# A change to a kernel

A Trainium2 kernel in Tile for eight cores. Each change is traced through the code before it is run; then its result is given, and at the end why.

## The inputs

From the reference program:

~~~python
kernel_name = 'mk_adaln_d1_jaxref_r4_2e6611'
~~~

The reference program's inputs, by name, type and shape, before any split over the cores:

~~~text
L0_attn_x: bfloat16 [16, 512, 256]
L0_attn_qkv_w: bfloat16 [768, 256]
L0_attn_qkv_b: bfloat16 [768]
L0_attn_proj_w: bfloat16 [256, 256]
L0_attn_proj_b: bfloat16 [256]
L0_ffn_gate_kernel: bfloat16 [256, 16]
L0_ffn_gate_bias: bfloat16 [16]
L0_ffn_w_gate: bfloat16 [16, 256, 128]
L0_ffn_w_up: bfloat16 [16, 256, 128]
L0_ffn_w_down: bfloat16 [16, 128, 256]
L0_ffn_sw_gate: bfloat16 [256, 256]
L0_ffn_sw_up: bfloat16 [256, 256]
L0_ffn_sw_down: bfloat16 [256, 256]
L0_c: bfloat16 [16, 256]
L0_wmod: bfloat16 [256, 1536]
~~~

## The kernel

This version passes the check below.

~~~python
from collections import deque
import ml_dtypes
import numpy as np
import concourse.tile as tile
from concourse import bass, mybir
FP = mybir.dt.float32
BF = mybir.dt.bfloat16
AF = mybir.ActivationFunctionType
ALU = mybir.AluOpType
AX = mybir.AxisListType
C = 256
NB = 2
N = 512
H = 16
E = 16
Q = 256
EPS = 1e-5
CHUNKS = [(0, 0, 2), (0, 2, 2), (1, 0, 2), (1, 2, 2)]
REACH = 70.0
SLACK = 60.0
RATE = 2.3
WAIT = 2.5
BG = 4
def input_shard_spec():
    ax = ("core_a", "core_b", "hbm")
    return {"L0_attn_x": (ax, None, None), "L0_c": (ax, None)}
def _consts():
    p = np.arange(128)
    d = p % 16
    inv = 1.0 / (10000.0 ** ((d // 2) * 2 / 16.0))
    ang = np.arange(N)[None, :] * inv[:, None]
    cos = np.cos(ang)
    sin = np.sin(ang) * np.where(d % 2 == 0, -1.0, 1.0)[:, None]
    mask = np.stack([p % 32 < 16, p % 32 >= 16, p % 32 == 16, p % 32 == 0], 1).astype(np.float32)
    tri = np.zeros((4, 4), np.float32)
    for g in range(4):
        for j in range(4):
            tri[g, j] = 1.0 if j < g else 0.0
    tri = np.broadcast_to(tri.reshape(1, 16), (128, 16))
    tof = (p[:, None] % 16 // 8 == np.arange(2)[None, :]).astype(np.float32)
    off = (p % 8 + N).astype(np.float32)[:, None]
    z = np.zeros((128, 248))
    z[p, 120 + p // 16] = 1.0
    place = np.zeros((2, 128, 128))
    for kk in range(128):
        c, h = divmod(kk, 16)
        for o in range(2):
            place[o, kk, 16 * (h % 8) + c + 8 * o] = 1.0
    blk = p[:, None] // 16 == np.arange(8)[None, :]
    f32 = np.concatenate([mask, tri, tof, off], 1).astype(np.float32)
    bf = np.concatenate([cos, sin, np.eye(128), z, place[0], place[1], blk], 1).astype(ml_dtypes.bfloat16)
    return np.ascontiguousarray(f32), np.ascontiguousarray(bf)
class K:
    def __init__(self, tc, ins, outs):
        self.tc, self.nc, self.ins, self.outs = tc, tc.nc, ins, outs
    def load(self):
        nc, w, ins = self.nc, self.wp, self.ins
        f32c, bfc = _consts()
        cf = nc.inline_tensor(f32c, name="cf32")
        cb = nc.inline_tensor(bfc, name="cbf16")
        self.x = w.tile([128, NB, 4, C], BF, name="x")
        self.qw = self.sp.tile([128, 6, C], BF, name="qw")
        self.wm = self.sp.tile([128, 2, 1536], BF, name="wm")
        self.cb = w.tile([128, 2 * N + 640], BF, name="cbt")
        self.cf = w.tile([128, 23], FP, name="cft")
        self.c = self.sp.tile([2, C], BF, name="c")
        self.brow = self.sp.tile([10, 128], BF, name="brow")
        self.pw = self.sp.tile([128, 2, C], BF, name="pw")
        x = ins["L0_attn_x"]
        wm = ins["L0_wmod"].rearrange("(k p) n -> p k n", p=128)
        qw = ins["L0_attn_qkv_w"].rearrange("(t p) c -> p t c", p=128)
        warm = w.tile([128, 1], FP, name="warm")
        nc.vector.memset(warm[:], 0.0)
        nc.scalar.activation(warm[:], warm[:], AF.Exp)
        nc.sync.dma_start(out=self.x[:, 0], in_=x[0].rearrange("(t p) c -> p t c", p=128))
        nc.scalar.dma_start(out=self.c[:], in_=ins["L0_c"][:, :])
        nc.scalar.dma_start(out=self.cb[:, 2 * N:2 * N + 128], in_=cb[:, 2 * N:2 * N + 128])
        nc.sync.dma_start(out=self.wm[:, :, 0:512], in_=wm[:, :, 0:512])
        nc.scalar.dma_start(out=self.brow[0:6, :], in_=ins["L0_attn_qkv_b"].rearrange("(t p) -> t p", p=128))
        nc.sync.dma_start(out=self.qw[:], in_=qw)
        nc.scalar.dma_start(out=self.brow[6:8, :], in_=ins["L0_attn_proj_b"].rearrange("(t p) -> t p", p=128))
        nc.gpsimd.dma_start(out=self.cf[:], in_=cf[:, :])
        nc.gpsimd.dma_start(out=self.cb[:, 2 * N + 128:], in_=cb[:, 2 * N + 128:])
        nc.sync.dma_start(out=self.cb[:, 0:2 * N], in_=cb[:, 0:2 * N])
        nc.sync.dma_start(out=self.x[:, 1], in_=x[1].rearrange("(t p) c -> p t c", p=128))
        nc.sync.dma_start(out=self.wm[:, :, 512:1536], in_=wm[:, :, 512:1536])
        nc.sync.dma_start(out=self.pw[:], in_=ins["L0_attn_proj_w"].rearrange("(t p) c -> p t c", p=128))
        self.gk = w.tile([128, 2, E], BF, name="gk")
        nc.sync.dma_start(out=self.gk[:], in_=ins["L0_ffn_gate_kernel"].rearrange("(k p) e -> p k e", p=128))
        self.gbias = w.tile([128, E], BF, name="gbias")
        nc.sync.dma_start(out=self.gbias[:], in_=ins["L0_ffn_gate_bias"].rearrange("(o e) -> o e", o=1).to_broadcast([128, E]))
        self.wg = w.tile([128, 2, 18, 128], BF, name="wg")
        self.wu = w.tile([128, 2, 18, 128], BF, name="wu")
        self.wd = w.tile([128, 18, C], BF, name="wd")
        nc.sync.dma_start(out=self.wg[:, :, 16:18], in_=ins["L0_ffn_sw_gate"].rearrange("(k p) (s m) -> p k s m", p=128, s=2))
        nc.sync.dma_start(out=self.wu[:, :, 16:18], in_=ins["L0_ffn_sw_up"].rearrange("(k p) (s m) -> p k s m", p=128, s=2))
        nc.sync.dma_start(out=self.wd[:, 16:18], in_=ins["L0_ffn_sw_down"].rearrange("(s p) h -> p s h", p=128))
        for k in range(2):
            nc.sync.dma_start(out=self.wg[:, k, 0:16], in_=ins["L0_ffn_w_gate"][:, k * 128:(k + 1) * 128, :].rearrange("e p m -> p e m"))
            nc.sync.dma_start(out=self.wu[:, k, 0:16], in_=ins["L0_ffn_w_up"][:, k * 128:(k + 1) * 128, :].rearrange("e p m -> p e m"))
        nc.sync.dma_start(out=self.wd[:, 0:16], in_=ins["L0_ffn_w_down"].rearrange("e p h -> p e h"))
        self.cos = self.cb[:, 0:N]
        self.sin = self.cb[:, N:2 * N]
        self.ident = self.cb[:, 2 * N:2 * N + 128]
        self.par = self.cf[:, 0:2]
        self.one = self.cf[:, 2:4]
        self.tri = self.cf[:, 4:20]
        self.t_of = self.cf[:, 20:22]
        self.off = self.cf[:, 22:23]
        self.band = self.cb[:, 2 * N + 128:2 * N + 376]
        self.place = self.cb[:, 2 * N + 376:2 * N + 632].rearrange("p (o m) -> p o m", o=2)
        self.blk = self.cb[:, 2 * N + 632:2 * N + 640]
        self.half = w.tile([128, 4], FP, name="half")
        nc.vector.memset(self.half[:], -0.5)
    def psum(self, shape, dt, tag, name):
        tag = "gu" if tag == "m" else tag
        return self.pp.tile(shape, dt, name=name, tag=tag, bufs={"s": 4, "o": 1, "gu": 2, "y": 1}[tag])
    def modulation(self):
        nc, w = self.nc, self.wp
        th = self.sp.tile([2, C], FP, name="cth")
        cs = self.sp.tile([2, C], FP, name="cs")
        nc.scalar.activation(th[:], self.c[:], AF.Tanh, scale=0.5)
        nc.vector.scalar_tensor_tensor(th[:], th[:], 1.0, self.c[:], ALU.add, ALU.mult)
        nc.vector.tensor_scalar(cs[:], th[:], 0.5, None, ALU.mult)
        sp = self.sp.tile([2, 3, C], BF, name="csp")
        r = self.sp.tile([2, C], FP, name="csr")
        nc.vector.tensor_copy(sp[:, 0], cs[:])
        nc.vector.tensor_tensor(r[:], cs[:], sp[:, 0], ALU.subtract)
        nc.vector.tensor_copy(sp[:, 1], r[:])
        nc.vector.tensor_tensor(sp[:, 2], r[:], sp[:, 1], ALU.subtract)
        ps = self.psum([128, 2, 3, 2], BF, "m", "cT")
        for k in range(2):
            for s in range(3):
                nc.tensor.transpose(ps[:, k, s, :], sp[:, s, k * 128:(k + 1) * 128], self.ident[0:2, 0:2])
        cT = self.sp.tile([128, 2, 6], BF, name="cTs")
        nc.vector.tensor_copy(cT[:], ps[:].rearrange("p k s b -> p k (s b)"))
        self.mod = w.tile([128, 12, 2], FP, name="mod")
        for part, (lo, hi) in enumerate(((0, 4), (4, 12))):
            mp = self.psum([128, hi - lo, 6], FP, "m", "modp")
            for j in range(lo, hi):
                for k in range(2):
                    nc.tensor.matmul(mp[:, j - lo], lhsT=self.wm[:, k, j * 128:(j + 1) * 128], rhs=cT[:, k], start=(k == 0), stop=(k == 1))
            nc.vector.tensor_reduce(self.mod[:, lo:hi], mp[:].rearrange("p j (s b) -> p j b s", b=2), AX.X, ALU.add)
            if part == 0:
                nc.vector.tensor_scalar(self.mod[:, 2:4], self.mod[:, 2:4], 1.0, None, ALU.add)
        nc.vector.tensor_scalar(self.mod[:, 8:10], self.mod[:, 8:10], 1.0, None, ALU.add)
        self.gm = {}
        for nm, j in (("a", 4), ("b", 10)):
            sg = w.tile([128, 2, 2], FP, name="sg" + nm)
            ab = w.tile([128, 2, 2], FP, name="ab" + nm)
            g = w.tile([128, 2, 2], BF, name="g" + nm)
            m = self.mod[:, j:j + 2]
            nc.vector.tensor_scalar(sg[:], m, 0.0, 2.0, ALU.is_ge, ALU.mult)
            nc.vector.tensor_scalar(ab[:], m, -1.0, None, ALU.mult)
            nc.vector.tensor_tensor(ab[:], ab[:], m, ALU.max)
            nc.vector.tensor_scalar(ab[:], ab[:], 0.25, None, ALU.max)
            nc.vector.scalar_tensor_tensor(g[:], sg[:], -1.0, ab[:], ALU.add, ALU.mult)
            self.gm[nm] = g
    def bcast_gates(self):
        nc, w = self.nc, self.wp
        self.gbc = {}
        for nm in ("a", "b"):
            t = w.tile([128, NB, C], FP, name="gbc" + nm)
            for b in range(NB):
                ps = self.psum([128, C], FP, "m", "gbp")
                for k in range(2):
                    nc.tensor.matmul(ps[:, k * 128:(k + 1) * 128], lhsT=self.gm[nm][:, k, b:b + 1].to_broadcast([128, 128]), rhs=self.ident, start=(k == 0), stop=True, skip_group_check=True)
                nc.vector.tensor_copy(t[:, b], ps[:])
                yield
            self.gbc[nm] = t
        pwT = self.sp.tile([128, 2, C], BF, name="pwT")
        ps = self.psum([128, 2, C], BF, "m", "pwp")
        for t in range(2):
            for k in range(2):
                nc.tensor.transpose(ps[:, k, t * 128:(t + 1) * 128], self.pw[:, t, k * 128:(k + 1) * 128], self.ident)
        nc.vector.tensor_copy(pwT[:], ps[:])
        yield
        self.pwg = w.tile([128, NB, 2, C], BF, name="pwg")
        for b in range(NB):
            for k in range(2):
                nc.gpsimd.tensor_tensor(self.pwg[:, b, k], pwT[:, k], self.gbc["a"][:, b], ALU.mult)
        yield
        ps = self.psum([128, C], FP, "m", "pbp")
        for k in range(2):
            nc.tensor.matmul(ps[:], lhsT=self.bcol[:, 4 + k:5 + k].to_broadcast([128, 128]), rhs=pwT[:, k], start=(k == 0), stop=False, skip_group_check=True)
        for k in range(2):
            nc.tensor.matmul(ps[:, k * 128:(k + 1) * 128], lhsT=self.bcol[:, 6 + k:7 + k].to_broadcast([128, 128]), rhs=self.ident, start=False, stop=(k == 1), skip_group_check=True)
        self.xb = w.tile([128, NB, 4, C], FP, name="xb")
        bb = self.sp.tile([128, NB, C], FP, name="bb")
        for b in range(NB):
            nc.vector.tensor_tensor(bb[:, b], ps[:], self.gbc["a"][:, b], ALU.mult)
        yield
        for b in range(NB):
            for t in range(4):
                nc.gpsimd.tensor_tensor(self.xb[:, b, t], self.x[:, b, t], bb[:, b], ALU.add)
                yield
    def weights(self):
        nc, w = self.nc, self.wp
        bs = self.sp.tile([12, 128], BF, name="bsw")
        nc.vector.tensor_copy(bs[0:8], self.brow[0:8])
        ps = self.psum([128, 8], BF, "m", "bp")
        nc.tensor.transpose(ps[:], bs[0:8], self.ident[0:8, 0:8])
        self.bcol = w.tile([128, 8], BF, name="bcol")
        nc.vector.tensor_copy(self.bcol[:], ps[:])
        sw = self.sp.tile([4, 128], BF, name="bsw2")
        sv = sw[:].rearrange("a (i two) -> a i two", two=2)
        bv = self.brow[0:4].rearrange("a (i two) -> a i two", two=2)
        nc.vector.tensor_copy(sv[:, :, 0], bv[:, :, 1])
        nc.vector.tensor_copy(sv[:, :, 1], bv[:, :, 0])
        ps2 = self.psum([128, 4], BF, "m", "bp2")
        nc.tensor.transpose(ps2[:], sw[:], self.ident[0:4, 0:4])
        self.bq = w.tile([128, 2, 4], FP, name="bq")
        nc.vector.tensor_copy(self.bq[:, 0], ps[:, 0:4])
        nc.vector.tensor_copy(self.bq[:, 1], ps2[:])
        self.wT = self.sp.tile([128, 2, 768], BF, name="wT")
        self.wR = self.sp.tile([128, 2, 512], BF, name="wR")
        for k in range(2):
            p = self.psum([128, 768], BF, "s", "wtp")
            for t in range(6):
                nc.tensor.transpose(p[:, t * 128:(t + 1) * 128], self.qw[:, t, k * 128:(k + 1) * 128], self.ident)
            nc.vector.tensor_copy(self.wT[:, k], p[:])
            src = self.wT[:, k, 0:512].rearrange("p (i two) -> p i two", two=2)
            dst = self.wR[:, k].rearrange("p (i two) -> p i two", two=2)
            nc.scalar.copy(dst[:, :, 0], src[:, :, 1])
            nc.scalar.copy(dst[:, :, 1], src[:, :, 0])
        nc.gpsimd.tensor_scalar(self.wd[:, 16:18], self.wd[:, 16:18], 0.5, None, ALU.mult)
        self.gb5 = w.tile([128, E], FP, name="gb5")
        nc.vector.tensor_scalar(self.gb5[:], self.gbias[:], 0.5, None, ALU.add)
    def ln_tiles(self, src, n, tag):
        nc, r = self.nc, self.rp
        st = r.tile([128, n, 6], FP, name="st" + tag)
        mv = r.tile([128, n, 2], FP, name="mv" + tag)
        ve = r.tile([128, n], FP, name="ve" + tag)
        rs = r.tile([128, n], FP, name="rs" + tag)
        for i in range(n):
            nc.vector.bn_stats(st[:, i], src(i))
        for i in range(n):
            nc.vector.bn_aggr(mv[:, i], st[:, i])
        nc.vector.tensor_scalar(ve[:], mv[:, :, 1], EPS, None, ALU.add)
        nc.gpsimd.tensor_tensor(rs[:], ve[:], self.half[:, 0:n], ALU.pow)
        return mv, rs
    def norm1(self, b):
        nc, r = self.nc, self.rp
        mv, rs = self.ln_tiles(lambda i: self.x[:, b, i], 4, "1")
        xh = r.tile([128, 4, C], BF, name="xh")
        for i in range(4):
            nc.vector.tensor_scalar(xh[:, i], self.x[:, b, i], mv[:, i, 0:1], rs[:, i:i + 1], ALU.subtract, ALU.mult)
        return xh
    def qkv(self, b, xh, ramp):
        nc, r = self.nc, self.rp
        big = "s" if ramp else "gu"
        hT = r.tile([128, 2, N], BF, name="hT")
        for k in range(2):
            ps = self.psum([128, N], BF, big, "htp")
            for i in range(4):
                nc.tensor.transpose(ps[:, i * 128:(i + 1) * 128], xh[:, i, k * 128:(k + 1) * 128], self.ident)
            if ramp:
                nc.scalar.activation(hT[:, k], ps[:], AF.Identity, scale=self.mod[:, 2 + k, b:b + 1], bias=self.mod[:, k, b:b + 1])
            else:
                nc.vector.tensor_scalar(hT[:, k], ps[:], self.mod[:, 2 + k, b:b + 1], self.mod[:, k, b:b + 1], ALU.mult, ALU.add)
        yield
        kp, qp, kk = self.kp[b], self.qp[b], self.kk
        va = self.va[b]
        nc.gpsimd.memset(va[:, :, :, 16:17], 1.0)
        qc, sqq = {}, {}
        def rope(t, dst, comp, sq, is_k):
            pa = self.psum([128, N], FP, big, "qa")
            pb = self.psum([128, N], FP, big, "qb")
            for k in range(2):
                nc.tensor.matmul(pa[:], lhsT=self.wT[:, k, t * 128:(t + 1) * 128], rhs=hT[:, k], start=(k == 0), stop=(k == 1))
            for k in range(2):
                nc.tensor.matmul(pb[:], lhsT=self.wR[:, k, t * 128:(t + 1) * 128], rhs=hT[:, k], start=(k == 0), stop=(k == 1))
            t1 = r.tile([128, N], FP, name="t1")
            t2 = r.tile([128, N], FP, name="t2")
            nc.vector.scalar_tensor_tensor(t1[:], pa[:], self.bq[:, 0, t:t + 1], self.cos, ALU.add, ALU.mult)
            nc.vector.scalar_tensor_tensor(t2[:], pb[:], self.bq[:, 1, t:t + 1], self.sin, ALU.add, ALU.mult)
            yield
            nc.gpsimd.tensor_tensor(comp, t1[:], t2[:], ALU.add)
            if ramp:
                nc.scalar.activation(sq, comp, AF.Square)
            else:
                yield
                nc.gpsimd.tensor_tensor(sq, comp, comp, ALU.mult)
            for par in range(2):
                if not is_k:
                    nc.vector.tensor_scalar(dst[:, par, t % 2], comp, self.par[:, par:par + 1], None, ALU.mult)
                elif ramp:
                    nc.scalar.activation(dst[:, par, t % 2], comp, AF.Identity, scale=self.par[:, par:par + 1], bias=self.one[:, par:par + 1])
                else:
                    nc.vector.tensor_scalar(dst[:, par, t % 2], comp, self.par[:, par:par + 1], self.one[:, par:par + 1], ALU.mult, ALU.add)
            yield
        def values():
            for i2 in range(2):
                p = self.psum([128, 2, C], FP, big, "vp")
                for i in range(2):
                    for k in range(2):
                        nc.tensor.matmul(p[:, i], lhsT=hT[:, k, (i2 * 2 + i) * 128:(i2 * 2 + i + 1) * 128], rhs=self.wT[:, k, 512:768], start=(k == 0 and i == 0), stop=(k == 1), skip_group_check=True)
                src = p[:].rearrange("p i (h d) -> p i h d", d=16)
                if ramp:
                    nc.scalar.copy(va[:, i2 * 2:i2 * 2 + 2, :, 0:16], src)
                else:
                    nc.vector.tensor_copy(va[:, i2 * 2:i2 * 2 + 2, :, 0:16], src)
                yield
        for ts in ([0], [1]) if ramp else ([0, 1],):
            for t in ts:
                yield from rope(2 + t, kp, kk[:, 1 + 2 * t], kk[:, 4 * t], True)
            nk = self.psum([128, 64], FP, "m", "nk")
            for t in ts:
                sq8 = kk[:, 4 * t].rearrange("p (n c) -> p c n", c=8)
                for c in range(8):
                    z = 120 - 16 * c - 8 * t
                    nc.tensor.matmul(nk[:], lhsT=self.band[:, z:z + 128], rhs=sq8[:, c], start=(t == ts[0] and c == 0), stop=(t == ts[-1] and c == 7))
            top = r.tile([128, 8], FP, name="top")
            ix = r.tile([128, 8], mybir.dt.uint16, name="ix")
            nc.vector.max(top[:], nk[:])
            nc.vector.max_index(ix[:], top[:], nk[:])
            tb = r.tile([128, 1], BF, name="tb")
            nc.vector.tensor_copy(tb[:], top[:, 4:5])
            ixt = r.tile([128, 2, 4], BF, name="ixt")
            nc.vector.tensor_tensor(ixt[:], ix[:, 0:4].unsqueeze(1).to_broadcast([128, 2, 4]), self.t_of.unsqueeze(2).to_broadcast([128, 2, 4]), ALU.mult)
            yield
            ip = self.psum([128, 2, 2], FP, "m", "ip")
            ixv = ixt[:].rearrange("p t (c o) -> p t c o", o=2)
            for o in range(2):
                nc.tensor.matmul(ip[:], lhsT=self.place[:, o], rhs=ixv[:, :, :, o], start=(o == 0), stop=(o == 1))
            iu = r.tile([128, 2, 4], mybir.dt.uint16, name="iu")
            nc.vector.tensor_scalar(iu[:].rearrange("p t (a c) -> p t a c", a=2), ip[:].unsqueeze(2).to_broadcast([128, 2, 2, 2]), 8.0, self.off, ALU.mult, ALU.add)
            kr = self.psum([128, 128], FP, "m", "kr")
            nc.tensor.matmul(kr[:], lhsT=tb[:].to_broadcast([128, 128]), rhs=self.ident, start=True, stop=True)
            kn = r.tile([128, H], FP, name="kn")
            nc.vector.tensor_reduce(kn[:], kr[:].rearrange("p (c h) -> p h c", c=8), AX.X, ALU.max)
            kt = {}
            for t in ts:
                kt[t] = r.tile([128, 36], BF, name=f"kt{t}")
                nc.gpsimd.indirect_copy(kt[t][:], kk[:, 2 * t:2 * t + 3].rearrange("p a n -> p (a n)"), iu[:, t, 0:3], i_know_this_is_slow=True)
            yield
            for t in ts:
                qc[t] = r.tile([128, N], BF, name="qc")
                sqq[t] = r.tile([128, N], BF, name="sqq")
                yield from rope(t, qp, qc[t][:], sqq[t][:], False)
            kb = {}
            for t in ts:
                kb[t] = r.tile([128, 8, 32], BF, name="kb")
                nc.vector.tensor_tensor(kb[t][:], kt[t][:, 0:32].unsqueeze(1).to_broadcast([128, 8, 32]), self.blk.unsqueeze(2).to_broadcast([128, 8, 32]), ALU.mult)
            yield
            nt_ = len(ts)
            mc = r.tile([128, 4, 8 * nt_], BF, name="mc", padded_shape=[128, 4, H])
            for u, t in enumerate(ts):
                for i2 in range(2):
                    p = self.psum([128, 2, 256], FP, big, "tp")
                    for i in range(2):
                        q0 = (2 * i2 + i) * 128
                        nc.tensor.matmul(p[:, i], lhsT=qc[t][:, q0:q0 + 128], rhs=kb[t][:].rearrange("p h i -> p (h i)"), start=(i == 0), stop=True, skip_group_check=True)
                    nc.vector.tensor_reduce(mc[:, 2 * i2:2 * i2 + 2, 8 * u:8 * u + 8], p[:].rearrange("p q (h i) -> p q h i", i=32), AX.X, ALU.max, negate=True)
                    yield
            nq = self.psum([128, 4, 8 * nt_], FP, "m", "nq")
            for i in range(4):
                for u, t in enumerate(ts):
                    nc.tensor.matmul(nq[:, i, 8 * u:8 * u + 8], lhsT=sqq[t][:, i * 128:(i + 1) * 128], rhs=self.blk, start=(i == 0 and u == 0), stop=True, skip_group_check=True)
            shp = [128, 4, 8 * nt_]
            d1 = r.tile(shp, FP, name="d1", padded_shape=[128, 4, H])
            d2 = r.tile(shp, FP, name="d2", padded_shape=[128, 4, H])
            fl = r.tile([128, 1], FP, name="fl")
            flb = r.tile([128, 1], BF, name="flb")
            nc.vector.tensor_scalar(d1[:], mc[:], -1.0, (REACH + SLACK) * 4.0, ALU.mult, ALU.add)
            nc.vector.scalar_tensor_tensor(d1[:], d1[:], 0.0, d1[:], ALU.max, ALU.mult)
            nc.vector.tensor_tensor(d2[:], nq[:], kn[:, 8 * ts[0]:8 * ts[-1] + 8].unsqueeze(1).to_broadcast(shp), ALU.mult)
            nc.vector.tensor_tensor(d2[:], d2[:], d1[:], ALU.is_gt)
            nc.vector.tensor_reduce(fl[:], d2[:], AX.XY, ALU.max)
            nc.vector.tensor_copy(flb[:], fl[:])
            yield
            fp = self.psum([1, 1], FP, "m", "fp")
            nc.tensor.matmul(fp[:], lhsT=flb[:], rhs=self.onec[:], start=True, stop=True)
            fi = r.tile([1, 1], mybir.dt.int32, name="fi")
            nc.vector.tensor_copy(fi[:], fp[:])
            yield
            if not ramp:
                yield
            ET = mybir.EngineType
            unsafe = nc.values_load(fi[0:1, 0:1], engines=(ET.PE, ET.DVE), min_val=0, max_val=128)
            with self.tc.If(unsafe > 0, preferred_fallthrough_block=False):
                for i in range(4):
                    for u, t in enumerate(ts):
                        for h in range(8):
                            j, par = h // 2, h % 2
                            p = self.psum([128, N], FP, big, "mx")
                            nc.tensor.matmul(p[:], lhsT=qp[32 * j:32 * j + 32, par, t, i * 128:(i + 1) * 128], rhs=kp[32 * j:32 * j + 32, par, t], start=True, stop=True)
                            nc.vector.tensor_reduce(mc[:, i, 8 * u + h:8 * u + h + 1], p[:], AX.X, ALU.max, negate=True)
                nc.vector.tensor_scalar(mc[:], mc[:], SLACK * 4.0, None, ALU.add)
            mp = self.psum([8 * nt_, 4, 128], BF, "m", "mp")
            for i in range(4):
                nc.tensor.transpose(mp[:, i], mc[:, i], self.ident)
            mT = r.tile([8 * nt_, N], BF, name="mT", bufs=1, padded_shape=[16, N])
            nc.vector.tensor_scalar(mT[:], mp[:].rearrange("a i n -> a (i n)"), SLACK * -4.0, None, ALU.add)
            for u, t in enumerate(ts):
                for par in range(2):
                    nc.sync.dma_start(out=qp[(16 if par == 0 else 0)::32, par, t], in_=mT[8 * u + par:8 * u + 8:2])
            yield
            if ts[0] == 0:
                yield from values()
    def attn_ticks(self, ci):
        nc, r = self.nc, self.mp
        b, t0, nt = CHUNKS[ci]
        qn, q0 = nt * 128, t0 * 128
        kp, qp = self.kp[b], self.qp[b]
        kn = 4 // nt
        for t in range(2):
            for par in range(2):
                hs = [8 * t + 2 * j + par for j in range(4)]
                pts = [r.tile([128, 4, qn], BF, name="P", bufs=8, padded_shape=[128, 4, Q]) for _ in hs]
                for k0 in range(0, 4, kn):
                    ss = [self.psum([128, kn, qn], FP, "s", "S") for _ in hs]
                    for i in range(kn):
                        kt = k0 + i
                        for j in range(4):
                            nc.tensor.matmul(ss[j][:, i], lhsT=kp[32 * j:32 * j + 32, par, t, kt * 128:(kt + 1) * 128], rhs=qp[32 * j:32 * j + 32, par, t, q0:q0 + qn], start=(i == 0), stop=True, skip_group_check=True)
                    def ex(j, k0=k0, ss=ss):
                        nc.scalar.activation(pts[j][:, k0:k0 + kn], ss[j][:], AF.Exp, scale=0.25)
                    if k0 + kn == 4:
                        for j, h in enumerate(hs):
                            self.pvq.append((ci, h, pts[j], par == 1 and j == 3))
                    yield ex
    def pv(self):
        nc, r = self.nc, self.mp
        ci, h, pt, last = self.pvq.popleft()
        b, t0, nt = CHUNKS[ci]
        qn, k = nt * 128, h // 8
        va = self.va[b]
        if h % 8 == 0:
            self.O = self.om[:, 0:nt * 136].rearrange("p (i h d) -> p i h d", i=nt, h=8)
        O = self.O
        for i in range(nt):
            for kt in range(4):
                nc.tensor.matmul(O[:, i, h % 8], lhsT=pt[:, kt, i * 128:(i + 1) * 128], rhs=va[:, kt, h], start=(kt == 0), stop=(kt == 3), skip_group_check=True)
        if last:
            if k == 0:
                self.aT[ci] = self.cp.tile([128, 2, qn], BF, name="aT", padded_shape=[128, 2, Q])
            iv = r.tile([128, nt, 8], FP, name="iv")
            nc.vector.reciprocal(iv[:], O[:, :, :, 16])
            at = r.tile([128, nt, 8, 16], BF, name="at", padded_shape=[128, 2, 8, 16])
            nc.vector.tensor_tensor(at[:], O[:, :, :, 0:16], iv[:].unsqueeze(3).to_broadcast([128, nt, 8, 16]), ALU.mult)
            self.aux.append(self.turn(ci, k, at))
    def turn(self, ci, k, at):
        nc = self.nc
        nt = CHUNKS[ci][2]
        tp = self.om[:, 272:272 + nt * 64].bitcast(BF)
        for i in range(nt):
            nc.tensor.transpose(tp[:, i * 128:(i + 1) * 128], at[:, i].rearrange("p h d -> p (h d)"), self.ident)
        nc.vector.tensor_copy(self.aT[ci][:, k], tp)
        if k == 1:
            self.aux.append(self.head(ci))
        yield
    def head(self, ci):
        nc, r = self.nc, self.mp
        b, t0, nt = CHUNKS[ci]
        qn = nt * 128
        aT = self.aT[ci]
        x2 = self.cp.tile([128, nt, C], FP, name="x2")
        pp = self.psum([128, nt, C], FP, "m", "prj")
        for i in range(nt):
            for k in range(2):
                nc.tensor.matmul(pp[:, i], lhsT=aT[:, k, i * 128:(i + 1) * 128], rhs=self.pwg[:, b, k], start=(i == 0 and k == 0), stop=(k == 1), skip_group_check=True)
        nc.vector.tensor_tensor(x2[:], pp[:], self.xb[:, b, t0:t0 + nt], ALU.add)
        mv, rs = self.ln_tiles(lambda i: x2[:, i], nt, "2")
        yield
        xh = r.tile([128, nt, C], BF, name="xh2")
        for i in range(nt):
            nc.vector.tensor_scalar(xh[:, i], x2[:, i], mv[:, i, 0:1], rs[:, i:i + 1], ALU.subtract, ALU.mult)
        yield
        hT = self.cp.tile([128, 2, qn], BF, name="h2T")
        tp = self.psum([128, 2, qn], BF, "m", "h2p")
        for k in range(2):
            for i in range(nt):
                nc.tensor.transpose(tp[:, k, i * 128:(i + 1) * 128], xh[:, i, k * 128:(k + 1) * 128], self.ident)
        for k in range(2):
            nc.scalar.activation(hT[:, k], tp[:, k], AF.Identity, scale=self.mod[:, 8 + k, b:b + 1], bias=self.mod[:, 6 + k, b:b + 1])
        yield
        lg = self.om[:, 400:400 + nt * E].rearrange("p (i e) -> p i e", i=nt)
        for i in range(nt):
            for k in range(2):
                nc.tensor.matmul(lg[:, i], lhsT=hT[:, k, i * 128:(i + 1) * 128], rhs=self.gk[:, k], start=(i == 0 and k == 0), stop=(k == 1), skip_group_check=True)
        th = r.tile([128, nt, E], FP, name="th")
        nc.scalar.activation(th[:], lg, AF.Tanh, scale=0.5)
        self.hd[ci] = [x2, hT, None]
        ne = 2 // nt
        self.units.extend((ci, e) for e in [16] + ([17] if ne == 1 else []) + list(range(0, 16, ne)))
        yield
        sc = r.tile([128, nt, E], FP, name="sc")
        nc.vector.scalar_tensor_tensor(sc[:], th[:], 0.5, self.gb5[:].unsqueeze(1).to_broadcast([128, nt, E]), ALU.mult, ALU.add)
        s4 = sc[:].rearrange("p t (a c) -> p (t a) c", c=2)
        psum_ = r.tile([128, 8 * nt], FP, name="psm")
        pmax = r.tile([128, 8 * nt], FP, name="pmx")
        gs = r.tile([128, 4 * nt], FP, name="gs")
        g2 = r.tile([128, 4 * nt], FP, name="g2")
        nc.vector.tensor_tensor(psum_[:], s4[:, :, 0], s4[:, :, 1], ALU.add)
        nc.vector.tensor_tensor(pmax[:], s4[:, :, 0], s4[:, :, 1], ALU.max)
        pv = psum_[:].rearrange("p (g c) -> p g c", c=2)
        mvv = pmax[:].rearrange("p (g c) -> p g c", c=2)
        nc.vector.tensor_tensor(gs[:], pv[:, :, 0], pv[:, :, 1], ALU.max)
        nc.vector.tensor_tensor(g2[:], mvv[:, :, 0], mvv[:, :, 1], ALU.add)
        nc.vector.tensor_tensor(gs[:], gs[:], g2[:], ALU.max)
        yield
        gt = r.tile([128, nt, 4, 4], FP, name="gt")
        eq = r.tile([128, nt, 4, 4], FP, name="eq")
        rk = r.tile([128, nt, 4], FP, name="rk")
        g3 = gs[:].rearrange("p (t g) -> p t g", t=nt)
        gj = g3.unsqueeze(2).to_broadcast([128, nt, 4, 4])
        gg = g3.unsqueeze(3).to_broadcast([128, nt, 4, 4])
        nc.vector.tensor_tensor(gt[:], gj, gg, ALU.is_gt)
        nc.vector.tensor_tensor(eq[:], gj, gg, ALU.is_equal)
        nc.vector.tensor_tensor(eq[:].rearrange("p t g j -> p t (g j)"), eq[:].rearrange("p t g j -> p t (g j)"), self.tri.unsqueeze(1).to_broadcast([128, nt, 16]), ALU.mult)
        nc.vector.tensor_tensor(gt[:], gt[:], eq[:], ALU.add)
        nc.vector.tensor_reduce(rk[:], gt[:], AX.X, ALU.add)
        yield
        ms = r.tile([128, nt, E], FP, name="ms")
        nc.vector.scalar_tensor_tensor(ms[:].rearrange("p t (g c) -> p (t g) c", c=4), rk[:].rearrange("p t g -> p (t g)").unsqueeze(2).to_broadcast([128, 4 * nt, 4]), 1.5, sc[:].rearrange("p t (g c) -> p (t g) c", c=4), ALU.is_lt, ALU.mult)
        yield
        m8 = r.tile([128, nt, 8], FP, name="m8")
        mr = self.mr[:, 0:nt]
        rm = r.tile([128, nt, E], FP, name="rm")
        for i in range(nt):
            nc.vector.max(m8[:, i], ms[:, i])
        nc.vector.tensor_copy(mr[:, :, 0:4], m8[:, :, 0:4])
        for i in range(nt):
            nc.vector.match_replace(rm[:, i], mr[:, i], ms[:, i], 0.0)
        yield
        wt = r.tile([128, nt, E], FP, name="wt")
        ws = r.tile([128, nt], FP, name="ws")
        nc.vector.tensor_tensor(wt[:], ms[:], rm[:], ALU.subtract)
        nc.vector.tensor_reduce(ws[:], m8[:, :, 0:4], AX.X, ALU.add)
        nc.vector.tensor_scalar(ws[:], ws[:], 1e-20, 0.8, ALU.add, ALU.mult)
        nc.vector.reciprocal(ws[:], ws[:])
        wb = r.tile([128, nt, E], BF, name="wb")
        for i in range(nt):
            nc.vector.tensor_scalar(wb[:, i], wt[:, i], ws[:, i:i + 1], None, ALU.mult)
        yield
        wbc = self.cp.tile([128, E, qn], BF, name="wbc", padded_shape=[128, E, qn])
        wp = self.om[0:16, 272:272 + nt * 64].bitcast(BF).rearrange("a (i n) -> a i n", i=nt)
        for i in range(nt):
            nc.tensor.transpose(wp[:, i], wb[:, i], self.ident)
        wT = r.tile([16, qn], BF, name="wTb")
        nc.vector.tensor_copy(wT[:], wp.rearrange("a i n -> a (i n)"))
        wd = self.dp.tile([16, qn], BF, name="wdr")
        nc.sync.dma_start(out=wd[:], in_=wT[:])
        nc.sync.dma_start(out=wbc[:], in_=wd[:].unsqueeze(0).to_broadcast([128, E, qn]))
        self.hd[ci][2] = wbc
        self.ready[ci] = self.now + WAIT
        yield
    def unit(self):
        nc, r = self.nc, self.mp
        if self.units and len(self.pend) < 11:
            ci, e = self.units.popleft()
            b, t0, nt = CHUNKS[ci]
            qn, ne = nt * 128, 2 // nt
            hT = self.hd[ci][1]
            gu = self.psum([128, 2, ne, qn], FP, "gu", "gu")
            for j, wsrc in enumerate((self.wg, self.wu)):
                for v in range(ne):
                    for k in range(2):
                        nc.tensor.matmul(gu[:, j, v], lhsT=wsrc[:, k, e + v], rhs=hT[:, k], start=(j == 0 and v == 0 and k == 0), stop=(k == 1), skip_group_check=True)
            t = r.tile([128, ne, qn], BF, name="tg", bufs=3)
            nc.scalar.activation(t[:], gu[:, 0], AF.Tanh, scale=0.5)
            a = r.tile([128, ne, qn], BF, name="ag", bufs=3)
            nc.vector.scalar_tensor_tensor(a[:], t[:], 1.0, gu[:, 0], ALU.add, ALU.mult)
            c1 = r.tile([128, ne, qn], BF, name="c1", bufs=12)
            nc.vector.tensor_tensor(c1[:], a[:], gu[:, 1], ALU.mult)
            self.pend.append((ci, e, c1))
        if self.pend and (self.pend[0][1] >= 16 or self.ready.get(self.pend[0][0], 1e9) <= self.now):
            ci, e, c1 = self.pend.popleft()
            nt = CHUNKS[ci][2]
            ne = 2 // nt
            if e < 16:
                c2 = r.tile([128, ne, nt * 128], BF, name="c2", bufs=5)
                nc.gpsimd.tensor_tensor(c2[:], c1[:], self.hd[ci][2][:, e:e + ne], ALU.mult)
            else:
                c2 = c1
            self.dq.append((ci, e, c2))
        if self.dq and (len(self.dq) > 3 or not self.pend):
            self.down()
    def down(self):
        nc, r = self.nc, self.mp
        ci, e, cc = self.dq.popleft()
        b, t0, nt = CHUNKS[ci]
        ne = 2 // nt
        if e == 16:
            self.y = self.psum([128, nt, C], FP, "y", "y")
        y = self.y
        for v in range(ne):
            for i in range(nt):
                nc.tensor.matmul(y[:, i], lhsT=cc[:, v, i * 128:(i + 1) * 128], rhs=self.wd[:, e + v], start=(e == 16 and v == 0 and i == 0), stop=(e + v == 15), skip_group_check=True)
        if e + ne == 16:
            yg = r.tile([128, nt, C], FP, name="yg", bufs=1)
            nc.vector.tensor_tensor(yg[:], y[:], self.gbc["b"][:, b].unsqueeze(1).to_broadcast([128, nt, C]), ALU.mult)
            mine = self.cp.tile([128, nt, C], BF, name="mine", bufs=3, padded_shape=[128, 2, C])
            nc.vector.tensor_tensor(mine[:], yg[:], self.hd[ci][0][:], ALU.add)
            self.aux.append(self.emit(ci, mine))
    def emit(self, ci, mine):
        nc = self.nc
        b, t0, nt = CHUNKS[ci]
        yield
        cc, every = self.cc, self.every[ci]
        inc = cc.remote_dma_broadcast_einops(every[:], mine[:].rearrange("p i c -> p (i c)"), remote_sem=cc.sems[ci], repeat="R p f -> S R p f")
        cc.wait_inc(cc.sems[ci], inc, acquire=[every[:]])
        ov = self.outs[0].rearrange("(r b) (t p) c -> p r b t c", b=2, p=128)
        for i in range(nt):
            nc.sync.dma_start(out=ov[:, :, b, t0 + i].rearrange("p r c -> r p c"), in_=every[:, :, i * C:(i + 1) * C])
        yield
    def step(self):
        while self.aux:
            if next(self.aux[0], "end") == "end":
                self.aux.popleft()
                continue
            if len(self.aux) > 1:
                self.aux.rotate(-1)
            return
    def second(self):
        xh = self.norm1(1)
        yield
        yield from self.bcast_gates()
        yield from self.qkv(1, xh, False)
    def main(self):
        self.pvq, self.aux, self.units, self.pend, self.dq = deque(), deque(), deque(), deque(), deque()
        bg = self.second()
        acc = 0.0
        for ci, (b, _, nt) in enumerate(CHUNKS):
            if b == 1:
                drain(bg)
            per = 2 if nt == 2 else 4
            for ex in self.attn_ticks(ci):
                self.now += 1
                ex(0)
                ex(1)
                self.step()
                acc += RATE
                n = int(acc)
                acc -= n
                if n:
                    self.unit()
                self.pvs(per // 2)
                ex(2)
                self.step()
                ex(3)
                for _ in range(n - 1):
                    self.unit()
                self.pvs(per // 2)
                self.step()
                for _ in range(BG):
                    next(bg, None)
        while self.pvq or self.aux or self.units or self.pend or self.dq:
            self.now += 0.4
            self.pvs(2)
            self.step()
            self.step()
            self.unit()
    def pvs(self, n):
        for _ in range(n):
            if self.pvq:
                self.pv()
    def run(self):
        tc = self.tc
        ET = mybir.EngineType
        with (
            tc.tile_pool(name="wp", bufs=1) as self.wp,
            tc.tile_pool(name="sp", bufs=1) as self.sp,
            tc.tile_pool(name="pp", bufs=1, space=bass.MemoryType.PSUM) as self.pp,
            tc.tile_pool(name="dp", bufs=2, space=bass.MemoryType.DRAM) as self.dp,
            tc.tile_pool(name="rp", bufs=2) as self.rp,
            tc.tile_pool(name="cp", bufs=2) as self.cp,
            tc.tile_pool(name="mp", bufs=2) as self.mp,
        ):
            nc = self.nc
            self.aT, self.hd, self.ready, self.now = {}, {}, {}, 0.0
            self.load()
            self.onec = self.wp.tile([128, 1], BF, name="onec")
            nc.vector.memset(self.onec[:], 1.0)
            self.mr = self.wp.tile([128, 2, 8], FP, name="mr")
            nc.gpsimd.memset(self.mr[:], -3.0e38)
            self.kk = self.sp.tile([128, 5, N], BF, name="kk")
            nc.gpsimd.memset(self.kk[:, 2], 0.0)
            self.qp = [self.wp.tile([128, 2, 2, N], BF, name=f"qp{b}") for b in range(NB)]
            self.kp = [self.wp.tile([128, 2, 2, N], BF, name=f"kp{b}") for b in range(NB)]
            self.va = [self.wp.tile([128, 4, H, 17], BF, name=f"va{b}") for b in range(NB)]
            self.om = self.pp.tile([128, 512], FP, name="om", tag="o", bufs=1)
            xh = [self.norm1(0)]
            self.modulation()
            self.weights()
            drain(self.qkv(0, xh[0], True))
            self.every = [self.dp.tile([8, 128, nt * C], BF, name=f"every{i}", bufs=1) for i, (_, _, nt) in enumerate(CHUNKS)]
            with tc.collective(replica_groups=[list(range(8))], shared_outs=[e[:] for e in self.every], sems=len(CHUNKS)) as self.cc:
                with tc.manual_schedule(engines={ET.PE, ET.Activation, ET.DVE, ET.Pool}):
                    self.main()
def drain(g):
    for _ in g:
        pass
def kernel(tc, ins, outs):
    K(tc, ins, outs).run()
~~~

## The check

Each version is built for the chip and then run in the instruction-level simulator with its race detector on. The run must end, and the outputs must be finite and agree with the reference within bounds. A version can fail by a data race, a semaphore race, a deadlock, NaN or inf, wrong values, a read of memory that it has not written, or a refusal by the build. The simulator fills memory that was never written with NaN and refuses most reads of bytes that still belong to an earlier tile. Tile gives a tile its slot at its first write; tiles of one tag take their slots in the order in which the code first writes them, while other ready work may be reordered; a deadlock over slots is found when the kernel is built.

## Change 1, to the kernel above

~~~diff
--- before.py
+++ after.py
@@ -20,7 +20,7 @@
 SLACK = 60.0
 RATE = 2.3
 WAIT = 2.5
-BG = 4
+BG = 2
 def input_shard_spec():
     ax = ("core_a", "core_b", "hbm")
     return {"L0_attn_x": (ax, None, None), "L0_c": (ax, None)}
@@ -239,6 +239,21 @@
         nc.vector.tensor_scalar(ve[:], mv[:, :, 1], EPS, None, ALU.add)
         nc.gpsimd.tensor_tensor(rs[:], ve[:], self.half[:, 0:n], ALU.pow)
         return mv, rs
+    def ln_steps(self, src, n, tag):
+        nc, r = self.nc, self.rp
+        st = r.tile([128, n, 6], FP, name="st" + tag)
+        mv = r.tile([128, n, 2], FP, name="mv" + tag)
+        ve = r.tile([128, n], FP, name="ve" + tag)
+        rs = r.tile([128, n], FP, name="rs" + tag)
+        for i in range(n):
+            nc.vector.bn_stats(st[:, i], src(i))
+            yield
+        for i in range(n):
+            nc.vector.bn_aggr(mv[:, i], st[:, i])
+            yield
+        nc.vector.tensor_scalar(ve[:], mv[:, :, 1], EPS, None, ALU.add)
+        nc.gpsimd.tensor_tensor(rs[:], ve[:], self.half[:, 0:n], ALU.pow)
+        return mv, rs
     def norm1(self, b):
         nc, r = self.nc, self.rp
         mv, rs = self.ln_tiles(lambda i: self.x[:, b, i], 4, "1")
@@ -301,9 +316,15 @@
                 else:
                     nc.vector.tensor_copy(va[:, i2 * 2:i2 * 2 + 2, :, 0:16], src)
                 yield
-        for ts in ([0], [1]) if ramp else ([0, 1],):
+        self.values = values
+        def chain(ts):
             for t in ts:
                 yield from rope(2 + t, kp, kk[:, 1 + 2 * t], kk[:, 4 * t], True)
+            if ramp:
+                for t in ts:
+                    qc[t] = r.tile([128, N], BF, name="qc")
+                    sqq[t] = r.tile([128, N], BF, name="sqq")
+                    yield from rope(t, qp, qc[t][:], sqq[t][:], False)
             nk = self.psum([128, 64], FP, "m", "nk")
             for t in ts:
                 sq8 = kk[:, 4 * t].rearrange("p (n c) -> p c n", c=8)
@@ -334,10 +355,12 @@
                 kt[t] = r.tile([128, 36], BF, name=f"kt{t}")
                 nc.gpsimd.indirect_copy(kt[t][:], kk[:, 2 * t:2 * t + 3].rearrange("p a n -> p (a n)"), iu[:, t, 0:3], i_know_this_is_slow=True)
             yield
-            for t in ts:
-                qc[t] = r.tile([128, N], BF, name="qc")
-                sqq[t] = r.tile([128, N], BF, name="sqq")
-                yield from rope(t, qp, qc[t][:], sqq[t][:], False)
+            if not ramp:
+                for t in ts:
+                    qc[t] = r.tile([128, N], BF, name="qc")
+                    sqq[t] = r.tile([128, N], BF, name="sqq")
+                    yield from rope(t, qp, qc[t][:], sqq[t][:], False)
+            yield "gathered"
             kb = {}
             for t in ts:
                 kb[t] = r.tile([128, 8, 32], BF, name="kb")
@@ -374,8 +397,8 @@
             fi = r.tile([1, 1], mybir.dt.int32, name="fi")
             nc.vector.tensor_copy(fi[:], fp[:])
             yield
-            if not ramp:
-                yield
+            yield "flag"
+            yield
             ET = mybir.EngineType
             unsafe = nc.values_load(fi[0:1, 0:1], engines=(ET.PE, ET.DVE), min_val=0, max_val=128)
             with self.tc.If(unsafe > 0, preferred_fallthrough_block=False):
@@ -396,8 +419,7 @@
                 for par in range(2):
                     nc.sync.dma_start(out=qp[(16 if par == 0 else 0)::32, par, t], in_=mT[8 * u + par:8 * u + 8:2])
             yield
-            if ts[0] == 0:
-                yield from values()
+        self.chain = chain
     def attn_ticks(self, ci):
         nc, r = self.nc, self.mp
         b, t0, nt = CHUNKS[ci]
@@ -439,10 +461,13 @@
             nc.vector.reciprocal(iv[:], O[:, :, :, 16])
             at = r.tile([128, nt, 8, 16], BF, name="at", padded_shape=[128, 2, 8, 16])
             nc.vector.tensor_tensor(at[:], O[:, :, :, 0:16], iv[:].unsqueeze(3).to_broadcast([128, nt, 8, 16]), ALU.mult)
+            self.norm_at = self.slot
             self.aux.append(self.turn(ci, k, at))
     def turn(self, ci, k, at):
         nc = self.nc
         nt = CHUNKS[ci][2]
+        for _ in range(3):
+            yield
         tp = self.om[:, 272:272 + nt * 64].bitcast(BF)
         for i in range(nt):
             nc.tensor.transpose(tp[:, i * 128:(i + 1) * 128], at[:, i].rearrange("p h d -> p (h d)"), self.ident)
@@ -456,16 +481,24 @@
         qn = nt * 128
         aT = self.aT[ci]
         x2 = self.cp.tile([128, nt, C], FP, name="x2")
+        yield
+        yield
         pp = self.psum([128, nt, C], FP, "m", "prj")
         for i in range(nt):
             for k in range(2):
                 nc.tensor.matmul(pp[:, i], lhsT=aT[:, k, i * 128:(i + 1) * 128], rhs=self.pwg[:, b, k], start=(i == 0 and k == 0), stop=(k == 1), skip_group_check=True)
         nc.vector.tensor_tensor(x2[:], pp[:], self.xb[:, b, t0:t0 + nt], ALU.add)
-        mv, rs = self.ln_tiles(lambda i: x2[:, i], nt, "2")
+        yield
+        mv, rs = yield from self.ln_steps(lambda i: x2[:, i], nt, "2")
+        yield
+        yield
         yield
         xh = r.tile([128, nt, C], BF, name="xh2")
         for i in range(nt):
             nc.vector.tensor_scalar(xh[:, i], x2[:, i], mv[:, i, 0:1], rs[:, i:i + 1], ALU.subtract, ALU.mult)
+            yield
+        yield
+        yield
         yield
         hT = self.cp.tile([128, 2, qn], BF, name="h2T")
         tp = self.psum([128, 2, qn], BF, "m", "h2p")
@@ -475,6 +508,8 @@
         for k in range(2):
             nc.scalar.activation(hT[:, k], tp[:, k], AF.Identity, scale=self.mod[:, 8 + k, b:b + 1], bias=self.mod[:, 6 + k, b:b + 1])
         yield
+        yield
+        yield
         lg = self.om[:, 400:400 + nt * E].rearrange("p (i e) -> p i e", i=nt)
         for i in range(nt):
             for k in range(2):
@@ -487,18 +522,24 @@
         yield
         sc = r.tile([128, nt, E], FP, name="sc")
         nc.vector.scalar_tensor_tensor(sc[:], th[:], 0.5, self.gb5[:].unsqueeze(1).to_broadcast([128, nt, E]), ALU.mult, ALU.add)
+        yield
         s4 = sc[:].rearrange("p t (a c) -> p (t a) c", c=2)
         psum_ = r.tile([128, 8 * nt], FP, name="psm")
         pmax = r.tile([128, 8 * nt], FP, name="pmx")
         gs = r.tile([128, 4 * nt], FP, name="gs")
         g2 = r.tile([128, 4 * nt], FP, name="g2")
         nc.vector.tensor_tensor(psum_[:], s4[:, :, 0], s4[:, :, 1], ALU.add)
+        yield
         nc.vector.tensor_tensor(pmax[:], s4[:, :, 0], s4[:, :, 1], ALU.max)
+        yield
         pv = psum_[:].rearrange("p (g c) -> p g c", c=2)
         mvv = pmax[:].rearrange("p (g c) -> p g c", c=2)
         nc.vector.tensor_tensor(gs[:], pv[:, :, 0], pv[:, :, 1], ALU.max)
+        yield
         nc.vector.tensor_tensor(g2[:], mvv[:, :, 0], mvv[:, :, 1], ALU.add)
+        yield
         nc.vector.tensor_tensor(gs[:], gs[:], g2[:], ALU.max)
+        yield
         yield
         gt = r.tile([128, nt, 4, 4], FP, name="gt")
         eq = r.tile([128, nt, 4, 4], FP, name="eq")
@@ -507,32 +548,49 @@
         gj = g3.unsqueeze(2).to_broadcast([128, nt, 4, 4])
         gg = g3.unsqueeze(3).to_broadcast([128, nt, 4, 4])
         nc.vector.tensor_tensor(gt[:], gj, gg, ALU.is_gt)
+        yield
         nc.vector.tensor_tensor(eq[:], gj, gg, ALU.is_equal)
+        yield
         nc.vector.tensor_tensor(eq[:].rearrange("p t g j -> p t (g j)"), eq[:].rearrange("p t g j -> p t (g j)"), self.tri.unsqueeze(1).to_broadcast([128, nt, 16]), ALU.mult)
+        yield
         nc.vector.tensor_tensor(gt[:], gt[:], eq[:], ALU.add)
+        yield
         nc.vector.tensor_reduce(rk[:], gt[:], AX.X, ALU.add)
+        yield
         yield
         ms = r.tile([128, nt, E], FP, name="ms")
         nc.vector.scalar_tensor_tensor(ms[:].rearrange("p t (g c) -> p (t g) c", c=4), rk[:].rearrange("p t g -> p (t g)").unsqueeze(2).to_broadcast([128, 4 * nt, 4]), 1.5, sc[:].rearrange("p t (g c) -> p (t g) c", c=4), ALU.is_lt, ALU.mult)
+        yield
         yield
         m8 = r.tile([128, nt, 8], FP, name="m8")
         mr = self.mr[:, 0:nt]
         rm = r.tile([128, nt, E], FP, name="rm")
         for i in range(nt):
             nc.vector.max(m8[:, i], ms[:, i])
+            yield
         nc.vector.tensor_copy(mr[:, :, 0:4], m8[:, :, 0:4])
+        yield
         for i in range(nt):
             nc.vector.match_replace(rm[:, i], mr[:, i], ms[:, i], 0.0)
+            yield
         yield
         wt = r.tile([128, nt, E], FP, name="wt")
         ws = r.tile([128, nt], FP, name="ws")
         nc.vector.tensor_tensor(wt[:], ms[:], rm[:], ALU.subtract)
+        yield
         nc.vector.tensor_reduce(ws[:], m8[:, :, 0:4], AX.X, ALU.add)
+        yield
         nc.vector.tensor_scalar(ws[:], ws[:], 1e-20, 0.8, ALU.add, ALU.mult)
+        yield
         nc.vector.reciprocal(ws[:], ws[:])
+        yield
         wb = r.tile([128, nt, E], BF, name="wb")
         for i in range(nt):
             nc.vector.tensor_scalar(wb[:, i], wt[:, i], ws[:, i:i + 1], None, ALU.mult)
+            yield
+        yield
+        yield
+        yield
         yield
         wbc = self.cp.tile([128, E, qn], BF, name="wbc", padded_shape=[128, E, qn])
         wp = self.om[0:16, 272:272 + nt * 64].bitcast(BF).rearrange("a (i n) -> a i n", i=nt)
@@ -540,6 +598,7 @@
             nc.tensor.transpose(wp[:, i], wb[:, i], self.ident)
         wT = r.tile([16, qn], BF, name="wTb")
         nc.vector.tensor_copy(wT[:], wp.rearrange("a i n -> a (i n)"))
+        yield
         wd = self.dp.tile([16, qn], BF, name="wdr")
         nc.sync.dma_start(out=wd[:], in_=wT[:])
         nc.sync.dma_start(out=wbc[:], in_=wd[:].unsqueeze(0).to_broadcast([128, E, qn]))
@@ -562,6 +621,8 @@
             nc.scalar.activation(t[:], gu[:, 0], AF.Tanh, scale=0.5)
             a = r.tile([128, ne, qn], BF, name="ag", bufs=3)
             nc.vector.scalar_tensor_tensor(a[:], t[:], 1.0, gu[:, 0], ALU.add, ALU.mult)
+            self.step()
+            self.step()
             c1 = r.tile([128, ne, qn], BF, name="c1", bufs=12)
             nc.vector.tensor_tensor(c1[:], a[:], gu[:, 1], ALU.mult)
             self.pend.append((ci, e, c1))
@@ -614,35 +675,45 @@
                 self.aux.rotate(-1)
             return
     def second(self):
+        yield from self.first_chain
         xh = self.norm1(1)
         yield
         yield from self.bcast_gates()
         yield from self.qkv(1, xh, False)
+        yield from self.chain([0, 1])
+        yield from self.values()
     def main(self):
-        self.pvq, self.aux, self.units, self.pend, self.dq = deque(), deque(), deque(), deque(), deque()
         bg = self.second()
         acc = 0.0
         for ci, (b, _, nt) in enumerate(CHUNKS):
             if b == 1:
                 drain(bg)
             per = 2 if nt == 2 else 4
-            for ex in self.attn_ticks(ci):
+            for n_tick, ex in enumerate(self.attn_ticks(ci)):
+                if ci == 0 and n_tick >= (4 if nt == 2 else 2):
+                    drain(self.first_chain)
                 self.now += 1
                 ex(0)
                 ex(1)
-                self.step()
                 acc += RATE
                 n = int(acc)
                 acc -= n
-                if n:
+                if n and self.units:
                     self.unit()
+                else:
+                    self.step()
                 self.pvs(per // 2)
+                next(bg, None)
                 ex(2)
                 self.step()
+                self.step()
+                next(bg, None)
                 ex(3)
-                for _ in range(n - 1):
-                    self.unit()
+                if n > 1 and self.units:
+                    for _ in range(n - 1):
+                        self.unit()
                 self.pvs(per // 2)
+                self.step()
                 self.step()
                 for _ in range(BG):
                     next(bg, None)
@@ -651,10 +722,15 @@
             self.pvs(2)
             self.step()
             self.step()
+            self.step()
             self.unit()
     def pvs(self, n):
+        self.slot += 1
+        n += len(self.pvq) > 5
         for _ in range(n):
             if self.pvq:
+                if self.pvq[0][1] % 8 == 0 and self.slot - self.norm_at < 2:
+                    return
                 self.pv()
     def run(self):
         tc = self.tc
@@ -684,11 +760,22 @@
             xh = [self.norm1(0)]
             self.modulation()
             self.weights()
+            self.pvq, self.aux, self.units, self.pend, self.dq = deque(), deque(), deque(), deque(), deque()
+            self.slot, self.norm_at = 0, -9
             drain(self.qkv(0, xh[0], True))
+            ch0, self.first_chain = self.chain([0]), self.chain([1])
+            to(ch0, "flag")
+            to(self.first_chain, "gathered")
+            drain(self.values())
+            drain(ch0)
             self.every = [self.dp.tile([8, 128, nt * C], BF, name=f"every{i}", bufs=1) for i, (_, _, nt) in enumerate(CHUNKS)]
             with tc.collective(replica_groups=[list(range(8))], shared_outs=[e[:] for e in self.every], sems=len(CHUNKS)) as self.cc:
                 with tc.manual_schedule(engines={ET.PE, ET.Activation, ET.DVE, ET.Pool}):
                     self.main()
+def to(g, mark):
+    for x in g:
+        if x == mark:
+            return
 def drain(g):
     for _ in g:
         pass
~~~

### Trace

1. Hunks in order:
 - `BG` goes from 4 to 2.
 - `ln_steps` is `ln_tiles` with yields; tags st2, mv2, ve2 and rs2 of `rp`.
 - `qkv` loses its loop; `chain(ts)` and `values` become generators stored on `self`. On the ramp the q rope moves before `nk`. Marks "gathered" and "flag" are added.
 - `pv` records `norm_at`; `turn` gets three yields.
 - `head` gets many yields: PSUM tag gu (prj, h2p), `om` columns, `mp` tags.
 - `unit` calls `step` twice between `a` and `c1`.
 - `second` runs `first_chain` first.
 - `main` guards `unit` with `self.units`, adds steps and bg calls, and drains `first_chain` at tick 4.
 - `pvs` gets a slot test.
 - `run` interleaves the two ramp chains.

2. Does chain 1 see live data? `to(ch0, "flag")` and `to(self.first_chain, "gathered")` take one `qc`, one `sqq`, one `top` and one `ix` each; `rp` has two slots of each. `kk` rows are 1 and 0 for t=0, 3 and 4 for t=1, with row 2 zeroed in `run`. `iu` and `kt1` are written before "gathered". `self.chain` is set when `qkv` has been drained, before its first call. Closed by `drain(self.qkv(0, xh[0], True))`.

3. Do the S matmuls of t=1 read `qp` before chain 1 has put its row there? At tick 4 `attn_ticks` emits those matmuls before the body reaches `drain(self.first_chain)`, so that drain alone is too late. Bg calls per tick are 1+1+2=4. After "gathered" the calls are kb, tp, tp, flb, fi, flag, yield, and the eighth emits the `If`, `mT` and the DMAs into `qp`. The eighth call is the last of tick 1, after `ex(3)`, so no S tile is waiting for an exp there, and the `qp` row precedes tick 4.

4. Does a step inside `unit` starve tag gu? The open unit holds one of two slots until `c1`. prj and h2p are each written and read within one segment of `head`, and prj's reader on DVE precedes `c1`. The second slot suffices.

5. Does `pvs` stall for ever? `self.slot += 1` precedes the test `self.slot - self.norm_at < 2`, so the second call after `norm_at` is set goes on. Closed.

6. Next the c1 ring: `c1 = r.tile(..., bufs=12)`, with `len(self.pend) < 11`. A c1 stays live in `pend`. For e 16 and 17 it stays live in `dq` too, because `c2 = c1`. With nt=2, ne=1, a chunk queues 16, 17, 0..15.

7. How long from `self.units.extend` to `ready`? The yields after it are: 1 after units, 1 sc, 6 through gs, 6 through rk, 2 ms, 2 max, 1 copy, 3 replace, 4 weights, 2 wb, 4, 1 wT: 33, so `ready` is set in segment 34. A tick with n=2 gives 2+2+2+2=8 steps, with n=3 ten. That is about 4 ticks, more when a turn shares `aux`. Then `self.now + WAIT` costs 3 more whole ticks. `ready` holds about 7 ticks, or 16 unit calls at RATE 2.3, after the extension.

8. Chunk 0: call 1 appends 16, pops it, `pend` is empty, so `down` runs at once; call 2 does the same with 17. Calls 3..13 append 0..10, and `pend` is 11. Eleven c1 are live, within 12. Further calls do nothing until ready(0).

9. After ready(0), one call pops without appending: `pend` 10. Each later call appends one, pops one. `dq` settles at three, since `len(self.dq) > 3` downs one per push and `pend` is never empty. When `units` runs dry, `if n and self.units` stops the calls, so those ten stay (nine if the last append is the first of two calls in `range(n - 1)`). If head(1) extends earlier, the count is ten as well.

10. Chunk 1 with p=10. Calls 1..10 append 16, 17, 0..7 and pop chunk 0's ten. Call 11 appends 8, pops 16; call 12 appends 9, pops 17. Now `pend` = (1,0)..(1,9) and `dq` = (0,15), (1,16), (1,17). Twelve c1 are live. Call 13 finds `len(self.pend)` = 10 and appends (1,10) before any pop: a thirteenth c1.

11. Case p=9: after call 11 `pend` is (1,0)..(1,8); call 12 appends (1,9). It could pop (1,0) only if ready(1) held at call 12, near 5.2 ticks; step 7 gives 7. Call 13 again makes the thirteenth.

12. Can the wait be met? The c1 of (1,10) on DVE waits for the release of an earlier c1: of (1,16) by the matmuls of `down`, or of (1,0) by Pool's multiply. `dq` is a FIFO, so `down` of (0,15) comes first and emits `nc.vector.tensor_tensor(yg[:], y[:], ...)`, later in DVE's order than the waiting c1. `down` of (1,16) then takes a new `y` of tag y, one slot, whose earlier tile is released only by that yg. Unless (1,0) is released first, DVE c1 waits for PE, PE waits for DVE yg, and yg is behind c1. `manual_schedule` names PE and DVE, so their order stands. The Trainium skill's PSUM page also makes VectorE a strict FIFO.

13. Does this count contradict the passing code? There six segments follow the extension, at three steps a tick: 2 ticks plus 3, 12 calls. So chunk 0 holds ten in `pend`. For chunk 1 the peak is then (1,0)..(1,9) plus 16 and 17, twelve, within 12. With the longer `head` chunk 1 goes one past that.

14. Remaining: two heads overlap at most at this point, so the double slots of `mp` suffice until chunk 1's call 13. `turn` and `wp` share `om` 272..399, with reads that Tile orders.

15. Ranking: the c1/y cycle, if (1,0) is not released first, needs no timing chance; it follows from the order in which the code is written, and the slots show it when the kernel is built. No race or unwritten read was found ahead of it. Forecast: a deadlock over slots in the c1 ring.

Verdict before the run: it deadlocks (chance of passing: 10 in 100).

### Result

The version deadlocked.

~~~text
concourse.bass_interp.DeadlockException: Deadlock detected!
Tile x2_2545 (needed by I-2576, InstTensorTensor from kernel.py::490) is waiting for a slot of tag 'x2' (without tag= or offset=, a tile's tag is its name) of pool 'cp' (bufs=2); all of that tag's slots are held by x2_1259, x2_2002.
Tile gu_2610 (needed by I-2611, InstMatmult from kernel.py::619) is waiting for a slot of tag 'gu' (without tag= or offset=, a tile's tag is its name) of pool 'pp' (bufs=2); all of that tag's slots are held by gu_2562, prj_2571.
If the tiles on a line above must be live at the same time, raise bufs= for their tag or give some of them another tag.
Core 0, ins I-2578, InstTensorTensor from kernel.py::627 deadlocked waiting for instruction I-2576, InstTensorTensor from kernel.py::490 to start in instruction I-2578
Core 0, ins I-2595, InstBNStats from kernel.py::249 deadlocked waiting for instruction I-2576, InstTensorTensor from kernel.py::490 to complete in instruction I-2595
Core 0, ins I-2595, InstBNStats from kernel.py::249 deadlocked waiting for instruction I-2578, InstTensorTensor from kernel.py::627 to start in instruction I-2595
Core 0, ins I-2612, InstMatmult from kernel.py::619 deadlocked waiting for instruction I-2611, InstMatmult from kernel.py::619 to start in instruction I-2612
Core 0, ins I-2613, InstMatmult from kernel.py::619 deadlocked waiting for instruction I-2612, InstMatmult from kernel.py::619 to start in instruction I-2613
Core 0, ins I-2616, InstActivation from kernel.py::621 deadlocked waiting for instruction I-2612, InstMatmult from kernel.py::619 to complete in instruction I-2616
Core 0, ins I-2616, InstActivation from kernel.py::621 deadlocked waiting for instruction I-2614, InstMatmult from kernel.py::619 to complete in instruction I-2616
Core 0, ins I-2618, InstTensorScalarPtr from kernel.py::623 deadlocked waiting for instructio
~~~

## Trying a fix

The message names x2, not the ring of step 6. x2_2545, written at kernel.py::490, finds both cp slots held by x2_1259 and x2_2002, the tiles of chunks 0 and 1. Chunk 0's is released only by the `mine` add in `down` of (0,15). Recounted, the added yields delay ready(0) to tick 23; in tick 27, inside the unit of (1,3), head(2) writes x2 when `down` has reached (0,7). c1 at 627 then queues behind that write on DVE, and the `mine` add comes later still: a cycle. gu_2562 is likely the open unit, prj_2571 its head's; the list is cut. A repair must supply a third x2. The count of step 10 stands for c1: at most eleven in `pend` plus two in `dq`, thirteen. Slots keep the change's spacing; shortening `head` would not.

~~~diff
--- before.py
+++ after.py
@@ -481,5 +481,5 @@
         qn = nt * 128
         aT = self.aT[ci]
-        x2 = self.cp.tile([128, nt, C], FP, name="x2")
+        x2 = self.cp.tile([128, nt, C], FP, name="x2", bufs=3)
         yield
         yield
@@ -624,5 +624,5 @@
             self.step()
             self.step()
-            c1 = r.tile([128, ne, qn], BF, name="c1", bufs=12)
+            c1 = r.tile([128, ne, qn], BF, name="c1", bufs=13)
             nc.vector.tensor_tensor(c1[:], a[:], gu[:, 1], ALU.mult)
             self.pend.append((ci, e, c1))
~~~

With three x2 slots head(2) writes at once, and `down` of (0,15) follows in tick 31, before head(3) writes its x2 in the closing loop. Thirteen c1 slots equal the bound, so (1,10) no longer waits. The last c2 of chunk 1 precedes the wbc of chunk 3, and h2T is free in time. The cost is 2560 bytes per partition on roughly 190 thousand. Race and value checks beyond the deadlock are untested, which is the main risk. Chance of passing: 77 in 100.

The patched version passed the check.

The pass bears out the x2 shortage. Thirteen c1 slots were not tried apart from the third x2. The patch cures the deadlock without adding order or dropping part of the change; it gives up 2560 bytes per partition. "A repair must supply a third x2" is too strong: pacing that writes chunk 0's `mine` before head(2)'s x2 would also do. The patched version was not run on a chip.

## Why change 1 failed

The rule, from the message and the code: a tile whose tag has every slot held waits for a release, and that release must neither come later on the same ordered engine nor depend on an instruction that does. x2's last reader is in `down`, not in `head`, and `manual_schedule` keeps DVE's order. The passing kernel had the same two slots; its shorter `head` let chunk 0 finish before the third x2 was written.

For c1 a bound is enough: slots that cover the limit of `pend` plus the c1 tiles that `dq` still holds through `c2 = c1` can never run short. Fewer will do where the release of some held slot neither comes later on the same ordered engine nor depends on an instruction that does, as twelve did in the passing kernel.

On a chip. The build stops while the instructions are being ordered, so no program exists and nothing reaches a chip.

The trace in hindsight. The outcome was forecast rightly, but not from the fault that stopped the run. Steps 10 to 12 and 15 name a thirteenth c1; the run stopped earlier, on x2. Their count holds when carried past that point.

Step 4, "The second slot suffices", holds only if prj's reader can run. The step did not check that reader's output tile. The patched version keeps two gu slots and the steps inside `unit`.

Step 14 checked only `mp`. x2 is in `cp` and lives until `mine`, so with this pacing the third head needs a third tile.

Step 15, "a deadlock over slots in the c1 ring", should put the x2 ring first.

Recounted and right: 33 yields, four bg calls a tick, and 8 or 10 steps in a tick whose unit calls all append. In step 9 the case that `units` runs dry does not arise for chunk 0: head(1) extends it first, so the guard holds back no pop there.

To carry over. When a change stretches a software pipeline with yields, list each ring tile with its last reader, which may lie in another function. Then check that, for at least one of the tiles that hold the slots, neither its last reader nor anything it waits for stands, in an ordered engine's stream, behind the first write of the tile that needs a slot.
